# A change to a kernel

A Trainium2 kernel in Tile. Each change is traced through the code before it is run; then its result is given, and at the end why.

## The inputs

From the reference program:

~~~python
kernel_name = 'mk_xattn_seq_d1_seqx_r2_d3dc25'
_drawn_inputs = setup_inputs
def setup_inputs(seed: int=0):
    np.random.seed(seed)
    _w = jnp.asarray
    def _rec_inputs():
        import jax
        import jax.numpy as jnp
        _rk = jax.random.key(seed)
        x = -0.0003929 + 0.9999 * jax.random.normal(jax.random.fold_in(_rk, 1), (8, 512, 1024), jnp.float32)
        _lenS = 512 - jax.random.randint(jax.random.fold_in(_rk, 7), (8,), 0, max(1, 512 // 4) + 1, jnp.int32)
        _lenS2 = 512 - jax.random.randint(jax.random.fold_in(_rk, 8), (8,), 0, max(1, 512 // 4) + 1, jnp.int32)
        _ctx_2048P = jax.random.normal(jax.random.fold_in(_rk, 11), (8, 16, 1024), jnp.float32)
        _ctx_2048c = jax.random.dirichlet(jax.random.fold_in(_rk, 511), 0.3 * jnp.ones((16,), jnp.float32), (8, 512))
        _ctx_2048t = jnp.einsum('bsk,bkd->bsd', _ctx_2048c, _ctx_2048P)
        _ctx_2048t = _ctx_2048t * jax.lax.rsqrt(jnp.mean(jnp.square(_ctx_2048t)) + 1e-12) * 0.953939
        ctx_2048 = 2.81802e-05 + 1.00001 * (_ctx_2048t + 0.3 * jax.random.normal(jax.random.fold_in(_rk, 611), (8, 512, 1024), jnp.float32))
        return (x, ctx_2048)
    x, ctx_2048 = _rec_inputs()
    def _L0_xattn_setup():
        import jax, jax.numpy as jnp
        import numpy as np
        B, C1, C2, N = (8, 512, 512, 1024)
        D = C2 // 8
        key = jax.random.key(seed)
        ks = jax.random.split(key, 8)
        s1 = 1.0 / np.sqrt(C1)
        s2 = 1.0 / np.sqrt(C2)
        return {'x1': jax.random.normal(ks[0], (B, C1, N), jnp.float32), 'x2': jax.random.normal(ks[1], (B, C2, N), jnp.float32), 'Wq': jax.random.uniform(ks[2], (D, C1), jnp.float32, -s1, s1), 'bq': jax.random.uniform(ks[3], (D,), jnp.float32, -s1, s1), 'Wk': jax.random.uniform(ks[4], (D, C2), jnp.float32, -s2, s2), 'bk': jax.random.uniform(ks[5], (D,), jnp.float32, -s2, s2), 'Wv': jax.random.uniform(ks[6], (C1, C2), jnp.float32, -s2, s2), 'bv': jax.random.uniform(ks[7], (C1,), jnp.float32, -s2, s2)}
    _L0_xattn_all = _L0_xattn_setup()
    _L0_xattn_in = {k: v for k, v in _L0_xattn_all.items() if k in ('Wq', 'bq', 'Wk', 'bk', 'Wv', 'bv')}
    del _L0_xattn_all
    return {'x': x, 'ctx_2048': ctx_2048, 'L0_xattn_Wq': _L0_xattn_in['Wq'], 'L0_xattn_bq': _L0_xattn_in['bq'], 'L0_xattn_Wk': _L0_xattn_in['Wk'], 'L0_xattn_bk': _L0_xattn_in['bk'], 'L0_xattn_Wv': _L0_xattn_in['Wv'], 'L0_xattn_bv': _L0_xattn_in['bv']}
def setup_inputs(seed=0):
    import zlib
    import numpy as np
    out = dict(_drawn_inputs(seed))
    spreads = {}
    factors = {'L0_xattn_bq': 2.746, 'L0_xattn_bk': 8.0}
    for name, (base, spread) in spreads.items():
        noise = np.random.default_rng([zlib.crc32(name.encode()), seed]).standard_normal(out[name].shape)
        drawn = base * np.exp(spread * noise) if base else spread * noise
        out[name] = jnp.asarray(drawn.astype(out[name].dtype))
    for name, factor in factors.items():
        out[name] = (out[name] * factor).astype(out[name].dtype)
    return out
~~~

## The kernel

This version passes the check below. Parts that the changes do not touch are left out, as marked.

~~~python
from contextlib import ExitStack
import concourse.bass as bass
import concourse.tile as tile
from concourse import mybir
from concourse.bass import ts
from concourse.bass_isa import ReduceOp
from concourse._compat import with_exitstack
F32 = mybir.dt.float32
AF = mybir.ActivationFunctionType
ALU = mybir.AluOpType
@with_exitstack
def kernel_body(
# ... lines 13 to 22 left out
):
    nc = tc.nc
    P = 128
    B, C, N = x1.shape
    D = 64
    CT = C // P
    H = 512
    MH = N // P // 2
# ... lines 31 to 33 left out
    sb = ctx.enter_context(tc.tile_pool(name="sb", bufs=1))
# ... lines 35 to 75 left out
    class Batch:
        def __init__(self, b):
# ... lines 78 to 84 left out
            self.lent = b == B - 2 and not self.six
# ... lines 86 to 101 left out
    def copied_s4(s):
        s.a["S4"] = sb.tile([P, MH, C // 2], F32, tag="aS4", name=f"aS4_{s.b}")
        nc.scalar.mul(s.a["S4"], s.a["S2"], -1.0)
    def add_s4(s):
        nc.gpsimd.dma_start(s.a["S4"], x2T[s.b, 0, 1], accum_op=ALU.add)
# ... lines 107 to 109 left out
    def end_s1(s):
        nc.gpsimd.dma_start(s.a["S1"], x2T[s.b, 1, 0], accum_op=ALU.add)
# ... lines 112 to 117 left out
    def add_11(s, k):
        nc.gpsimd.dma_start(s.a[k], x2T[s.b, 0, 0], accum_op=ALU.add)
# ... lines 120 to 150 left out
    def scores(s, h, i, bank=None, parts=(slice(0, 512),)):
        if i == 0:
            s.e[h] = sb.tile([P, 2, MH, H], F32, tag=f"e{h}", name=f"e_{s.b}_{h}")
        e = s.e[h]
        name = f"{s.b}_{h}_{i}"
        ps = [
            ps_a.tile([P, H], F32, tag=f"{bank}{g}", name=f"ps_s{bank}{g}_{name}")
            if bank else ps_s.tile([P, H], F32, tag="s", name=f"ps_s{g}_{name}")
            for g in range(2)
        ]
        def score(n):
            for g, r in ((0, lo), (1, hi)):
                nc.tensor.matmul(
                    ps[g][:, n], s.k[r, ts(i, P)], s.q[r, ts(h, H)][:, n], start=True, stop=True
                )
        for n in parts:
            score(n)
        def copy(*halves):
            for g in halves or range(2):
                nc.scalar.copy(e[:, g, i, :], ps[g])
        copy.ps, copy.score = ps, score
        return copy
    def fold(s, h, i, kind, op):
        e = s.e[h]
        if i == 1:
            tag = "r" if (kind, s.b, h) == ("sum", 0, 0) else "fold"
            s.mx[h] = sb.tile([P, 2, H], F32, tag=tag, name=f"{kind}_{s.b}_{h}")
        f = s.mx[h]
        nc.vector.tensor_tensor(f, e[:, :, 0, :] if i == 1 else f, e[:, :, i, :], op)
    def folds(s, h, kind, op, to=MH):
        for i in range(1, to):
            fold(s, h, i, kind, op)
# ... lines 183 to 186 left out
    def highest(s, h, halves=True):
        if halves:
            fold_halves(s, h, ALU.max)
        s.top[h] = sb.tile([P, H], F32, tag="top", name=f"top_{s.b}_{h}", bufs=2)
        nc.gpsimd.partition_all_reduce(s.top[h], s.mx[h][:, 0, :], P, ReduceOp.max)
# ... lines 192 to 194 left out
    def total_0(s):
        s.mx[0] = f = sb.tile([P, 2, H], F32, tag="fold", name=f"sum_{s.b}_0")
        x, y = (s.inner[i, "m"].rearrange("q z k (p f) -> q z k p f", p=D) for i in (1, 2))
# ... lines 198 to 205 left out
    def sum_1(s):
        t = s.t["T3"]
        s.mx[1] = sb.tile([P, 2, H], F32, tag="fold", name=f"sum_{s.b}_1")
        nc.vector.tensor_tensor(s.mx[1], t[:, 0:2, :], t[:, 2:4, :], ALU.add)
        fold_halves(s, 1, ALU.add)
    def total_1(s):
        sum_1(s)
        reduce_total(s, 1)
# ... lines 214 to 223 left out
        to = row.rearrange("o (p f) -> (o p) f", p=P)
        if h == 0 and s.b > 1:
            nc.vector.tensor_tensor(few[:, 0, :], few[:, 0, :], few[:, 1, :], ALU.add)
            to = row.rearrange("o (z p f) -> (o p) z f", z=2, p=D)
        nc.vector.reciprocal(few, few)
        nc.gpsimd.dma_start(to, few)
    def spread(s, h):
        s.rden[h] = s.den[h]
        queue = nc.sync if s.b >= B - 2 else nc.gpsimd
        queue.dma_start(s.rden[h], s.row[h].broadcast_to([P, H]))
    def shares(s, h):
        invert(s, h)
        spread(s, h)
    def first_exponentials(s, g, i):
        e = s.e[0][:, g, i, :]
        nc.vector.tensor_tensor(e, e, s.top[0], ALU.subtract)
        nc.scalar.activation(e, e, AF.Exp)
    def lower(s, h, i):
        e = s.e[h][:, :, i, :]
        top = s.top[h].unsqueeze(1).to_broadcast([P, 2, H])
        nc.vector.tensor_tensor(e, e, top, ALU.subtract)
    def turn_top(s):
        nc.scalar.mul(s.top[0], s.top[0], -1.0)
    def lower_late(s):
        top = s.top[0].unsqueeze(1).to_broadcast([P, 2, H])
        nc.gpsimd.dma_start(s.e[0][:, :, 3, :], top, accum_op=ALU.add)
    def copy_22(s, j):
        if j == 0:
            s.y["22"] = sb.tile([P, 2, H], F32, tag="y22", name=f"y22_{s.b}")
        nc.scalar.copy(s.y["22"][:, j, :], s.bank["a", j])
    def lowers(s, h, of, to):
        for i in range(of, to):
            lower(s, h, i)
            yield
    def exponential(s, h, i):
        e = s.e[h][:, :, i, :]
        nc.scalar.activation(e, e, AF.Exp)
    def exponentials(s, h, i):
        lower(s, h, i)
        exponential(s, h, i)
    def right_sums(t, k):
        x, y, op = {
            "T1": ("12", "11", ALU.subtract),
            "T2": ("T1", "22", ALU.add),
            "T3": ("22", "12", ALU.add),
            "T2 of T3": ("T3", "11", ALU.subtract),
        }[k]
        nc.vector.tensor_tensor(t[k[:2]], t[x], t[y], op)
    def open_t(s):
# ... lines 273 to 276 left out
        s.t["T3"] = s.t["12"]
# ... lines 278 to 283 left out
    def add_t4(s):
        t4 = s.t["T4"]
        for i in (0, 2):
            nc.gpsimd.dma_start(t4[:, i : i + 2, :], s.t["T2"][:, i : i + 2, :], accum_op=ALU.add)
    def begin_t1(s, i):
        nc.scalar.mul(s.t["T1"][:, i : i + 2, :], s.t["22"][:, i : i + 2, :], -1.0)
    def end_t1(s):
        for i in (0, 2):
            nc.gpsimd.dma_start(
                s.t["T1"][:, i : i + 2, :], s.t["T2"][:, i : i + 2, :], accum_op=ALU.add
            )
    def sum_t3(s, i):
        t3 = s.t["T3"][:, i : i + 2, :]
        nc.gpsimd.dma_start(t3, s.t["22"][:, i : i + 2, :], accum_op=ALU.add)
    def copy_u6(s, j):
        if j == 0:
            s.tmp[6] = sb.tile([P, 2, H], F32, tag="u6", name=f"uy6_{s.b}")
# ... lines 301 to 307 stand in the diff
        for k, i in order if s.b == 0 else sorted(order):
            right_sums({n: v[:, i : i + 2, :] for n, v in s.t.items()}, k)
    def half_sums(s, part, *ks):
        for k in ks:
            right_sums({n: v[:, part, :] for n, v in s.t.items()}, k)
    def parts_6(s, k0):
        def part(j, k):
            nc.tensor.matmul(
                s.bank["a", j], s.a["S2"][:, k, ts(j, P)], s.t["T2"][:, k, :], start=False, stop=False, skip_group_check=True
            )
        if k0 == 0:
# ... lines 319 to 322 left out
        s.tmp[6] = sb.tile([P, 2, H], F32, tag="u6", name=f"uy6_{s.b}")
        for j in range(2):
            for k in (k0, k0 + 1):
                part(j, k)
            nc.scalar.copy(s.tmp[6][:, j, :], s.bank["a", j])
# ... lines 328 to 339 left out
    def sum_y(s, k):
        y = s.y
        if k == "T2":
            for n in ("T1", "T2", "T4"):
                y[n] = sb.tile([P, 2, H], F32, tag=f"y{n}", name=f"y{n}_{s.b}")
            nc.vector.tensor_tensor(y["T2"], y["11"], y["T3"], ALU.add)
        else:
            nc.vector.tensor_tensor(y[k], y["22" if k == "T1" else "21"], y["T2"], ALU.subtract)
# ... lines 348 to 351 left out
    MULT = {
# ... lines 353 to 355 left out
        7: ("S3", "T3", "c", True),
        5: ("S1", "T1", "a", False),
        3: ("S4", "22", "a", False),
        4: ("22", "T4", "c", False),
    }
    def o_bank(s, bank):
        return {"a": "c", "c": "a"}[bank] if s.b == B - 1 else bank
    def multiply(s, stage, i, left, right, n_k, hook=None, rows=range(2)):
# ... lines 364 to 369 left out
        for j in rows:
# ... lines 371 to 384 left out
            if i in (1, 6, 5):
                if j == 0:
                    s.tmp[i] = sb.tile([P, 2, H], F32, tag=f"u{i}", name=f"u{stage}{i}_{s.b}")
                nc.scalar.copy(s.tmp[i][:, j, :], ps)
# ... lines 389 to 399 left out
    LEFT = (
        ("S3", "11", "21", ALU.subtract),
        ("S2", "S3", "22", ALU.subtract),
        ("S1", "21", "22", ALU.add),
        ("S4", "12", "S2", ALU.add),
    )
    def weave(*streams):
        streams = list(streams)
        while streams:
            for stream in list(streams):
                if next(stream, "end") == "end":
                    streams.remove(stream)
# ... lines 412 to 418 left out
    LEFT_SUM = (
        ("S3", "21", "11", ALU.subtract),
        ("S2", "22", "S3", ALU.subtract),
        ("S1", "21", "22", ALU.subtract),
        ("S4", "12", "S2", ALU.subtract),
    )
    def left_stream(s, i, x, tag):
        v = {f"{p + 1}{q + 1}": x[:, ts(q, MH // 2), ts(p, P)] for p in range(2) for q in range(2)}
        sums = sb.tile([P, 4, MH // 2, P], F32, tag=tag, name=f"aI{i}_{s.b}")
        s.inner[i] = v
        for z, (k, x, y, op) in enumerate(LEFT_SUM if i in (1, 2) else LEFT):
            v[k] = sums[:, z]
            nc.vector.tensor_tensor(v[k], v[x], v[y], op)
            yield
    def inner_left(s, i, x, tag):
        weave(left_stream(s, i, x, tag))
    def right_stream(s, i, x, *tags):
        half = x.shape[1] // 2
        v = {f"{q + 1}{r + 1}": x[:, ts(q, half), ts(r, H // 2)] for q in range(2) for r in range(2)}
        last = 4 // len(tags)
        shape = [P, last, half, H // 2]
# ... lines 440 to 442 left out
        if i in (1, 2):
            for z, k in enumerate(("T1", "T2", "T4", "T3")):
                v[k] = sums[z // last][:, z % last]
            s.inner[i, "t"], s.inner[i, "m"] = v, sums[-1][:, last - 2 : last]
            sums_t = (
                ("T1", "12", "11", ALU.subtract),
                ("T3", "22", "12", ALU.add),
                ("T2", "T3", "11", ALU.subtract),
                ("T4", "21", "T2", ALU.subtract),
# ... lines 452 to 456 left out
        both, t2, t4 = sums[0][:, 0:2], sums[-1][:, last - 2], sums[-1][:, last - 1]
        part = x.rearrange("p (q k) (r n) -> p q k r n", q=2, r=2)
        nc.vector.tensor_tensor(
            both, part[:, :, :, 1, :], part[:, 0].rearrange("p k r n -> p r k n"), ALU.subtract
# ... lines 461 to 467 left out
    def inner_right(s, i, x, *tags):
        weave(right_stream(s, i, x, *tags))
# ... lines 470 to 499 left out
    def multiply_573(s):
        s.inner["o7"], s.inner["o3"] = inner_w["o7"], inner_w["o3"]
        a = [ps_a.tile([P, H], F32, tag=f"a{j}", name=f"ps_oa{j}_{s.b}_7") for j in range(2)]
        chain, third = inner_parts(s, "o7")
# ... lines 504 to 506 left out
        v = sb.tile([P, H], F32, tag="top", name=f"vo73_{s.b}", bufs=2)
# ... lines 508 to 530 left out
        for x in ORDER573:
# ... lines 532 to 546 left out
            elif x[0] == 4:
                part, k = divmod(x[1], 2)
                if x[1] == 2:
                    s.bank["last"] = last = ps_a.tile([P, H], F32, tag="c0", name="ps_last")
# ... lines 551 to 582 left out
    def copy_o6(s):
        s.tmp[6] = sb.tile([P, 2, H], F32, tag="u6", name=f"uo6_{s.b}")
# ... lines 585 to 590 left out
    def multiply_all_573(s, hook):
        s.inner["o7"], s.inner["o3"] = inner_w["o7"], inner_w["o3"]
        (a0, a1), copy = (s.bank["a", 0], s.bank["a", 1]), nc.scalar.copy
        chain_3 = ps_s.tile([P, H], F32, tag="s", name=f"ps_io3chain_{s.b}")[:, left]
        v = sb.tile([P, H], F32, tag="top", name=f"vo73_{s.b}", bufs=2)
        v7, v3 = v[:, left], v[:, right]
        u3 = s.tmp[3] = sb.tile([P, 2, H], F32, tag="r", name=f"uo3_{s.b}")
        inner_product(s, "o3", 1, chain_3, True, u3[:, 0, left])
        inner_product(s, "o3", 7, s.third, False, v3)
        inner_product(s, "o6", 3, a0[:, right], False)
        chain, third = inner_parts(s, "o7")
        copy(third, s.v6o)
# ... lines 603 to 605 left out
        u5 = s.tmp[5] = sb.tile([P, 2, H], F32, tag="u5", name=f"uo5_{s.b}")
        steps = {
            (7, 1): (chain, True, [c0[:, left]]),
            (7, 7): (third, False, [v7]),
            (7, 6): (chain, False, [c1[:, left]]),
            (7, 2): (c0[:, left], False, []),
            (7, 5): (chain, False, [c0[:, right], c1[:, right]]),
# ... lines 613 to 633 left out
        def complete(b1, v):
            b = b1.rearrange("p (a n) -> p a n", a=2)
            nc.vector.tensor_tensor(b, b, v.unsqueeze(1).to_broadcast([P, 2, H // 2]), ALU.add)
        s.complete = lambda: complete(c1, v7), lambda: complete(u3[:, 1, :], v3)
    def multiply_57(s, hook):
        s.inner["o7"] = inner_w["o7"]
        on, fresh = o_bank(s, "a"), o_bank(s, "c")
        bank = [ps_a.tile([P, H], F32, tag=f"{fresh}{j}", name=f"ps_o{fresh}{j}_{s.b}_7") for j in range(2)]
        s.bank[fresh, 0], s.bank[fresh, 1] = b0, b1 = bank
        chain, third = inner_parts(s, "o7")
        if s.one:
            v = sb.tile([P, H], F32, tag="top", name=f"vo7_{s.b}", bufs=2)[:, left]
        else:
            v = sb.tile([P, 2, H], F32, tag="aI3", name=f"vo7_{s.b}")[:, 0, left]
        s.tmp[5] = sb.tile([P, 2, H], F32, tag="u5", name=f"uo5_{s.b}")
        def plain(i, j, *ks):
            ps, (ka, kb) = s.bank[on, j], (("S1", "T1"), ("S4", "22"))[i == 3]
# ... lines 651 to 659 left out
            if i == 5 and 1 in ks:
                nc.scalar.copy(s.tmp[5][:, j, :], ps)
        plain(5, 0, 0, 1)
        inner_product(s, "o7", 1, chain, True, b0[:, left])
        inner_product(s, "o7", 7, third, True, v)
        hook(0)
        plain(5, 1, 0)
        inner_product(s, "o7", 6, chain, False, b1[:, left])
        hook(1)
        inner_product(s, "o7", 2, b0[:, left], False)
        plain(5, 1, 1)
        inner_product(s, "o7", 5, chain, False, b0[:, right])
        inner_product(s, "o7", 4, b1[:, left], False)
        nc.scalar.copy(b1[:, right], chain)
        plain(3, 0, 0)
        inner_product(s, "o7", 3, b0[:, right], False)
        plain(3, 0, 1)
        plain(3, 1, 0, 1)
        def complete():
            b = b1.rearrange("p (a n) -> p a n", a=2)
            nc.vector.tensor_tensor(b, b, v.unsqueeze(1).to_broadcast([P, 2, H // 2]), ALU.add)
        return complete
    def multiply_seeded(s, i, v_tag, hooks={}, bank=None):
        bank = bank or MULT[i][2]
        def fresh(j):
            s.bank[bank, j] = ps = ps_a.tile(
                [P, H], F32, tag=f"{bank}{j}", name=f"ps_y{bank}{j}_{s.b}_{i}"
            )
            return ps
        b0 = fresh(0)
        if s.six and i == 2:
            chain = ps_s.tile([P, H], F32, tag="s", name=f"ps_i{i}chain_{s.b}")[:, left]
            third = s.third
        else:
            chain, third = s.parts if s.six and i == 6 else inner_parts(s, i)
        if s.six and i == 1:
            s.third = third
            v = s.v1 = sb.tile([P, H // 2], F32, tag="v1", name=f"v1_{s.b}")
        elif v_tag == "top" or s.b == B - 1 and v_tag == "r":
            v = sb.tile([P, H], F32, tag="top", name=f"v{i}_{s.b}", bufs=2)[:, left]
        else:
            v = sb.tile([P, 2, H], F32, tag=v_tag, name=f"v{i}_{s.b}")[:, 0, left]
        seeded = s.six and i in (2, 6, 5)
        if seeded and i == 5:
            nc.scalar.copy(third, s.v6)
        def step(z, ps, opens, out=None, of=None):
            inner_product(s, i, z, ps, opens)
            if out is not None:
                nc.scalar.copy(out, of)
            if z in hooks:
                hooks[z]()
        step(1, chain, True, b0[:, left], chain)
        step(7, third, not seeded, v, third)
        if s.six and i == 6:
            s.v6 = v
        b1 = fresh(1)
        step(6, chain, False, b1[:, left], chain)
        step(2, b0[:, left], False)
        step(5, chain, False, b0[:, right], chain)
        step(4, b1[:, left], False, b1[:, right], chain)
        step(3, b0[:, right], False)
        def complete(b1=b1):
            b = b1.rearrange("p (a n) -> p a n", a=2)
            nc.vector.tensor_tensor(b, b, v.unsqueeze(1).to_broadcast([P, 2, H // 2]), ALU.add)
        return complete
# ... lines 725 to 727 left out
    ORDER41 = (
        (4, 1), ("o1", 7), ("o1", 1), (4, 7), (4, 6), ("o1", 6), (4, 2),
        ("o1", 2), ("o1", 4), ("o1", 5), (4, 5), ("o1", 3), (4, 4), (4, 3),
    )
    ORDER41_6 = (
        (4, 1), (4, 7), (4, 6), (4, 2, 0), ("o1", 7), ("o1", 1), (4, 2, 1), (4, 5, 0),
        ("o1", 6), ("o1", 2), (4, 5, 1), ("o1", 4), ("o1", 5), (4, 4), ("o1", 3), (4, 3),
    )
    ORDER41_7 = (
        (4, 1), (4, 7), ("o1", 7), ("o1", 1), (4, 6), ("o1", 6), ("o1", 2),
        (4, 2), (4, 5), ("o1", 4), ("o1", 5), (4, 4), ("o1", 3), (4, 3),
    )
    ORDER41_3 = (
        *ORDER41[:-2], (4, 4), ("o6", 1), (4, 3), ("o6", 6), ("o6", 7), ("o6", 2), ("o6", 4), ("o6", 5),
    )
    def multiply_41(s, hook=None):
        s.inner["o1"] = inner_w["o1"]
# ... lines 745 to 751 stand in the diff
            s.inner["o6"] = inner_w["o6"]
        to, grow = "ac" if last else "ca"
        c, a = (
            [ps_a.tile([P, H], F32, tag=f"{k}{j}", name=f"ps_o{k}{j}_{s.b}_1") for j in range(2)] for k in (to, grow)
        )
        a0, a1 = ([x[:, left], x[:, right]] for x in a)
        for j in range(2):
            s.bank["four", j], s.bank[to, j], s.bank[grow, j] = (four0, four1)[j], c[j], a[j]
        if last:
            v = sb.tile([P, H], F32, tag="top", name=f"v41_{s.b}", bufs=2)
        else:
            v = sb.tile([P, 2, H], F32, tag="r", name=f"v41_{s.b}")[:, 0]
        v4, v1, copy = v[:, left], v[:, right], nc.scalar.copy
        c0, c1, f0, f1 = ([x[:, left], x[:, right]] for x in (*c, four0, four1))
        if last:
# ... lines 767 to 773 stand in the diff
        else:
            chain, third = inner[0][:, left], inner[1][:, left]
            seeded = s.six and s.b < B - 2
            if seeded:
                nc.scalar.mul(third, s.v6, -1.0)
            steps = {
                (4, 1): (chain, True, [(f0[0], chain)]),
                (4, 7): (third, not seeded, [(v4, third)]),
                (4, 5): (chain, False, [(f0[1], chain)]),
                (4, 4): (f1[0], False, [(f1[1], chain)]),
            }
        steps |= {
            (4, 6): (chain, False, [(f1[0], chain)]),
            (4, 2): (f0[0], False, []),
            (4, 3): (f0[1], False, []),
            ("o1", 7): (c1[1], True, []),
            ("o1", 1): (c1[0], False, [(c0[0], c1[0]), (v1, c1[1])]),
            ("o1", 6): (c1[0], False, [(c1[1], c1[0])]),
            ("o1", 2): (c0[0], False, []),
            ("o1", 4): (c1[0], False, []),
            ("o1", 5): (c1[1], False, [(c0[1], c1[1])]),
            ("o1", 3): (c0[1], False, []),
        }
        def complete(b1, v):
            b = b1.rearrange("p (a n) -> p a n", a=2)
# ... lines 799 to 804 left out
        order = (ORDER41_6, ORDER41_7)[s.b - B + 2] if s.b >= B - 2 else ORDER41_3 if s.three else ORDER41
        for i, z, *ks in order:
# ... lines 807 to 813 left out
            elif (i, z) == ("o6", 7):
                s.third = third_6 = ps_s.tile([P, H], F32, tag="s", name=f"ps_io6third_{s.b}")[:, left]
                s.v6o = sb.tile([P, H // 2], F32, tag="aI3", name=f"vo6_{s.b}")
                steps["o6", 7] = (third_6, True, [(s.v6o, third_6)])
            ps, opens, copies = steps[i, z]
            n_k = s.inner[i]["11"].shape[1]
            ka, kb, _, _ = MULT[z]
            for k in ks or range(n_k):
                nc.tensor.matmul(
                    ps,
                    s.inner[i][ka][:, k, :],
                    s.inner[i, "t"][kb][:, k, :],
# ... lines 826 to 833 left out
            if (i, z) == ("o1", 3):
                complete(c[1], v1)
                if s.three:
# ... lines 837 to 842 left out
            elif (i, z) == ("o6", 1):
                copy(s.m1[:, 1, :], c[1])
        if s.six and not seeded:
            nc.vector.tensor_tensor(v4, v4, s.v6, ALU.subtract)
        complete(four1, v4)
    def join_67(s):
        nc.vector.tensor_tensor(s.tmp[6], s.tmp[6], s.tmp[7], ALU.add)
    def join_61(s):
        s.tmp[6] = sb.tile([P, 2, H], F32, tag="u6", name=f"uy6_{s.b}")
        for j in range(2):
            nc.vector.tensor_tensor(s.tmp[6][:, j, :], s.bank["a", j], s.tmp[1][:, j, :], ALU.add)
    def copy_7(s, j):
        if j == 0:
            s.tmp[7] = sb.tile([P, 2, H], F32, tag="u1", name=f"uy7_{s.b}")
        nc.scalar.mul(s.tmp[7][:, j, :], s.bank["c", j], -1.0)
    def evict_t3(s):
        s.y["T3"] = y = sb.tile([P, 2, H], F32, tag="y12", name=f"yT3_{s.b}")
        for j in range(2):
            nc.vector.tensor_tensor(
                y[:, j, :], s.tmp[7][:, j, :], s.bank["c", j], ALU.subtract
            )
    def scale_y(s, *ks):
        for k in ks:
            rden = s.rden[k in ("T3", "22")].unsqueeze(1).to_broadcast([P, 2, H])
            nc.vector.tensor_tensor(s.y[k], s.y[k], rden, ALU.mult)
    RESULT = {"11": ("c", 1), "22": ("c", 5), "12": ("a", None), "21": ("c", 6)}
    def evict_y(s, k):
        bank, add = RESULT[k]
# ... lines 871 to 875 left out
        for j in (1, 0) if bank == "four" and not s.three else range(2):
            if k == "21":
                nc.vector.tensor_tensor(y[:, j, :], s.tmp[add][:, j, :], s.bank[bank, j], ALU.subtract)
            else:
                nc.vector.tensor_tensor(y[:, j, :], s.bank[bank, j], s.tmp[add][:, j, :], ALU.add)
# ... lines 881 to 883 left out
    def add_x1(s, k):
        nc.gpsimd.dma_start(s.tmp[RESULT[k][1]], block(s, k, x1), accum_op=ALU.add)
    def with_x1(s, k, j):
        r, h = int(k[0]) - 1, int(k[1]) - 1
        x = s.x[:, 2 * r + j, ts(h, H)]
        nc.vector.tensor_tensor(x, x, s.tmp[6 if k == "21" else 5][:, j, :], ALU.add)
    def evict_o(s, k, hook=None, rows=range(2), between=None):
        bank, add = RESULT[k] if k != "11" else ("c" if s.one else "p", None)
        if k == "12" and s.three:
# ... lines 893 to 895 left out
        if s.b == B - 1 and k == "12":
# ... lines 897 to 900 left out
        if s.b == B - 1:
# ... lines 902 to 906 left out
        if add is None:
# ... lines 908 to 912 left out
        else:
            u = s.tmp[add]
            o = sb.tile([P, 2, H], F32, tag="y12", name=f"o{k}_{s.b}") if k == "21" else u
# ... lines 916 to 921 left out
        def leave():
            if k != "21":
                nc.gpsimd.dma_start(o, block(s, k, x1), accum_op=ALU.add)
            nc.sync.dma_start(block(s, k, out), o)
        if hook is None and k in ("12", "22"):
# ... lines 927 to 931 left out
            nc.vector.tensor_tensor(o, o, s.bank["last"][:, left], ALU.add)
# ... lines 933 to 1004 left out
        s.mx[0] = f = sb.tile([P, 2, H], F32, tag="fold", name=f"max_{s.b}_0")
# ... lines 1006 to 1022 left out
        highest(s, 0, halves=False)
# ... lines 1024 to 1056 left out
    def scores_and(n, h, i_bank, bank, project):
        for i in range(MH):
            scores(n, h, i, bank if i == i_bank else None)()
# ... lines 1060 to 1062 left out
    def period(s, n, nn, nnn):
        late = s.b >= 1
        five = late and n is not None
# ... lines 1066 to 1072 left out
        def next_queries():
            evict = queries(nn, None if s.six else "c0")
            load_x(nn, x2)
# ... lines 1076 to 1078 left out
        def next_keys():
            keys(nn)
            if nnn:
                load_x(nnn, x1)
        def scores_0(*sums):
            then = scores_and(n, 0, 1 + s.six, "c", next_queries if nn else nothing)
            if s.six:
                add_t4(s)
                if nn:
                    copy_u6(s, 0)
                    copy_u6(s, 1)
                    nc.gpsimd.dma_start(s.tmp[6], s.tmp[1], accum_op=ALU.add)
# ... lines 1091 to 1093 left out
                weave(folds(n, 0, "max", ALU.max), *sums, singly(*early))
                highest(n, 0)
            elif s.b:
                sums_7, = sums
                if s.b == 1:
                    weave(left_values("o3", "S4"), left_values("o6", "S2"))
                if nn is None:
                    next(sums_7)
                weave(sums_7, folds(n, 0, "max", ALU.max))
                highest(n, 0)
            return then
        def while_11(j):
            if five and j == 0 and nn:
                exponential(n, 0, 3)
        def while_57(j):
            if nn:
                exponential(n, 1, j)
            elif j == 0:
# ... lines 1112 to 1114 left out
        def while_41(x):
            if x == ("o1", 6):
                exponential(n, 0, 2)
                copy_yt4(s, 0)
            elif x == ("o1", 5):
                copy_yt4(s, 1)
        def while_573(x):
            i = {(7, 1): 0, (3, 6): 1, (3, 5): 2}.get(x)
            if i is not None:
# ... lines 1124 to 1126 left out
                elif i == 1:
                    sum_t3(n, 0)
# ... lines 1129 to 1136 left out
        if s.b == 0:
# ... lines 1138 to 1147 left out
            fold(s, 0, 3, "sum", ALU.add)
            weave(left_stream(s, 5, s.a["S1"], "i2"))
# ... lines 1150 to 1154 left out
            load_x(nn, x1)
# ... lines 1156 to 1158 left out
            sum_e(s, "T3")
            weave(right_stream(s, 5, s.t["T1"], "y21", "u5"))
            total_1(s)
# ... lines 1162 to 1164 left out
            shares(s, 0)
            weave(left_stream(s, 7, s.a["S3"], "yT4"), right_stream(s, 7, s.t["T3"], "yT1", "yT2"))
            complete_5 = multiply_seeded(s, 5, "r")
            value_sums("S4")
            weave(left_stream(s, 3, s.a["S4"], "aI3"), right_stream(s, 3, s.t["22"], "eT1"))
            complete_5()
            complete_7 = multiply_seeded(s, 7, "y12")
            fold(n, 0, 1, "max", ALU.max)
            complete_7()
            copy_7(s, 0)
            fold(n, 0, 2, "max", ALU.max)
            fold(n, 0, 3, "max", ALU.max)
            highest(n, 0)
            shares(s, 1)
            complete_3 = multiply_seeded(s, 3, "r", {7: lambda: copy_7(s, 1)}, "c")
            join_67(s)
            evict_y(s, "22")
            weave(left_values("o7", "21"))
            lower(n, 0, 0)
            lower(n, 0, 1)
            complete_3()
            evict_t3(s)
            weave(left_stream(s, 4, s.a["22"], "a12"), right_stream(s, 4, s.t["T4"], "eT2"))
            scale_y(s, "11", "T3", "22")
        else:
            complete_1 = multiply_seeded(s, 1, "y11", {
                4: lambda: copied_s4(s), 6: lambda: begin_t1(s, 2) if (s.six or s.lent) and s.b > 2 else None
            } if s.b > 1 else {2: lambda: exponential(s, 1, 3)})
            early = s.b > 1 and n is not None
            if not s.six:
                complete_1()
            sum_e(s, *(("T2 of T3",) if s.six or s.lent else ("T2",) if early else ("T1", "T2")))
            if s.six or s.lent:
                end_t1(s)
            sums_5 = (
                left_stream(s, 5, s.a["S1"], "i2"),
                right_stream(s, 5, s.t["T1"], *(("aI3", "y21") if s.six else ("yT1", "yT2") if s.lent else ("y21", "u1"))),
            )
            sums_7 = right_stream(s, 7, s.t["T3"], *(("y21", "u1") if s.lent else ("yT1", "yT2")))
            if s.lent:
# ... lines 1205 to 1215 stand in the diff
                for leave in s.leave:
                    leave()
            if n and not early:
                invert(s, 0)
            if s.b > 1 and not s.six:
                add_s4(s)
            if s.six:
                weave(left_stream(s, 6, s.a["S2"], "i2"), right_stream(s, 6, s.t["T2"], "yT2", "y21"))
            else:
                if s.b == 1:
                    weave(sums_5[0], left_values("o1", "11"))
                if n and nn is None:
                    next(sums_5[1])
                    weave(sums_5[0])
                weave(*sums_5)
            if n is None:
                invert(s, 0)
# ... lines 1233 to 1239 stand in the diff
            if n is None:
# ... lines 1241 to 1250 stand in the diff
                copy_t4(s, (0,))
                multiply_seeded(s, 6, "top", {6: lambda: copy_t4(s, (2,))})
            else:
                if n:
                    copy_t4(s)
                    add_t4(s)
                first(6)
            if s.six:
                weave(left_stream(s, 7, s.a["S3"], "yT4"), sums_7)
            else:
                if n:
                    weave(left_stream(s, 7, s.a["S3"], "yT4"))
                if s.b == 1:
                    sum_a(s, "S4")
                    total_1(s)
            if n:
                if nn is None:
                    spread(s, 0)
                evict_q = scores_0(*(sums_5 if s.six else (sums_7,)))
# ... lines 1270 to 1276 stand in the diff
                )
            else:
# ... lines 1279 to 1285 stand in the diff
                    leave()
            if n:
                sums_3 = right_stream(s, 3, s.t["22"], "eT2" if s.six else "eT1")
                if s.six:
                    if nn is None:
                        complete_7()
                    weave(left_stream(s, 3, s.a["S4"], "a12"))
                    if s.b > 1:
                        spread(s, 1)
                    else:
                        shares(s, 1)
                    if nn:
                        complete_7()
                    weave(sums_3)
                else:
                    next(sums_3)
                    if s.b == 1:
                        shares(s, 1)
                    weave(*([left_stream(s, 3, s.a["S4"], "aI3")] if nn else []), sums_3)
                if nn or not s.six:
# ... lines 1306 to 1311 stand in the diff
                    lower(n, 0, 1)
                complete_5 = multiply_seeded(s, 5, "yT4", {7: lambda: copy_7(s, 0), 6: lambda: copy_7(s, 1)}, "a")
                nc.gpsimd.dma_start(s.tmp[6], s.tmp[7], accum_op=ALU.add)
                complete_5()
                if nn is None:
                    lower(n, 0, 0)
# ... lines 1318 to 1327 stand in the diff
                lower(n, 0, 1)
            complete_3 = multiply_seeded(s, 3, "r", hooks, "c")
            if s.six:
                lower(n, 0, 2)
                turn_top(n)
# ... lines 1333 to 1344 stand in the diff
                weave(right_4)
            if n:
                weave(left_stream(s, 4, s.a["22"], "aI3" if s.six else "a12"), right_stream(s, 4, s.t["T4"], "eT1" if s.six else "eT2"))
            if s.six and s.b > 1:
                scale_y(s, "11")
                inner_right(s, "o1", s.y["11"], "i2")
            complete_3()
            evict_t3(s)
        if n:
            if s.b:
                load_a(n, "11")
            if nn is None:
                load_x(n, x1)
            if nn:
                scores_and(n, 1, 2, "a", nothing)
            else:
                scores(n, 1, 0)()
                scores(n, 1, 1)()
# ... lines 1363 to 1369 stand in the diff
                if s.b:
                    begin_s1(n)
                    end_s1(n)
                next_keys()
        if five and nn is None:
            scale_y(s, "T3")
            fold(n, 1, 1, "max", ALU.max)
            sum_y(s, "T2")
            fold(n, 1, 2, "max", ALU.max)
        elif s.three:
            scale_y(s, "T3")
            fold(n, 1, 1, "max", ALU.max)
            sum_y(s, "T2")
            fold(n, 1, 2, "max", ALU.max)
            fold(n, 1, 3, "max", ALU.max)
            inner_right(s, "o6", s.y["T2"], sb.tile([P, 4, 1, H // 2], F32, tag="u5", name=f"eIo6_{s.b}"))
            both = sb.tile([P, 2, 4, 1, H // 2], F32, tag="eT2", name=f"eIo37_{s.b}")
            inner_right(s, "o7", s.y["T3"], both[:, 1])
            scale_y(s, "22")
        elif five:
            scale_y(s, "11")
            weave(
                right_stream(s, "o1", s.y["11"], "i2"),
                in_turn(singly(lambda: scale_y(s, "T3")), folds(n, 1, "max", ALU.max, 2)),
            )
            sum_y(s, "T2")
            fold(n, 1, 2, "max", ALU.max)
            scale_y(s, "22")
        else:
            if late:
                scale_y(s, "T3", "22")
            sum_y(s, "T2")
            if s.b == 0:
                sum_y(s, "T1")
        hooks = {}
        if s.b == 0:
            hooks = {6: lambda: exponential(n, 0, 1)}
        if five:
            if s.three:
                products = multiply_41(s, while_41)
                next(products)
                inner_right(s, "o3", s.y["22"], both[:, 0])
                highest(n, 1)
# ... lines 1413 to 1419 stand in the diff
                next(products, None)
                if nn:
                    copy_yt4(s)
                if s.six:
                    exponential(n, 0, 2)
            if nn is None:
                begin_s1(n)
                end_s1(n)
        elif late:
            weave(multiply_41(s))
        else:
            complete_4 = multiply_seeded(s, 4, "r", hooks)
            copy_first(n, 0)
            complete_4()
            begin_s1(n)
            end_s1(n)
        if n:
            load_a(n, "12")
        if nn:
            load_a(nn, "21", "22")
        evict_y(s, "21")
        scale_y(s, "21")
        if five and nn:
            nc.gpsimd.dma_start(s.y["T4"], s.y["21"], accum_op=ALU.add)
        if n is None:
            sum_y(s, "T1")
        if five:
            if not s.three:
                next(sums_o7)
            if nn is None:
                scale_y(s, "22")
            if s.three:
                products = multiply_all_573(s, while_573)
                next(products)
                join_o6(s)
                copy_o6(s)
            sum_y(s, "T1")
            weave(
                in_turn(lowers(n, 0, MH if s.six else 2, MH), lowers(n, 1, 0, 2)),
                iter(()) if s.three else sums_o7,
# ... lines 1460 to 1463 left out
        if n is None:
            sum_y(s, "T4")
            inner_right(s, "o7", s.y["T3"], "eT1")
        if s.b == 0:
            second(1)
        if s.b == 0:
            exponentials(n, 0, 2)
            lower(n, 0, 3)
            add_tile(n, 0, 2)
            inner_right(s, "o7", s.y["T3"], "eT1")
            weave(folds(n, 1, "max", ALU.max))
            highest(n, 1)
            inner_left(n, 1, n.a["11"], "i2")
        if not s.three:
# ... lines 1478 to 1480 left out
        if five and not s.six:
# ... lines 1482 to 1484 left out
        elif n:
            add_x1(s, "21")
        else:
            nc.gpsimd.dma_start(s.x[:, 2:4, 0:H], s.tmp[6], accum_op=ALU.add)
# ... lines 1489 to 1493 left out
        if n:
            if five:
                sums_1 = left_stream(n, 1, n.a["11"], "i2")
                next(sums_1)
                weave(
                    sums_1,
                    singly(lambda: lower(n, 1, 2), lambda: lower(n, 1, 3) if nn else sum_y(s, "T4")),
                )
        if n is None:
            inner_right(s, "o3", s.y["22"], "eT2")
            multiply_573(s)
        elif s.three:
            weave(products)
            complete_7, complete_3 = s.complete
        elif late:
            complete_7 = multiply_57(s, while_57)
            if five:
                if nn is None:
                    exponential(n, 1, 1)
                exponential(n, 1, 2)
                if nn:
                    exponential(n, 1, 3)
                early_s2()
        else:
            complete_7 = multiply_57(s, lambda j: early_s2() if j else None)
            add_11(n, "S3")
            exponentials(n, 1, 0)
        if n is None:
            pass
        elif s.three:
            sums_2 = left_stream(n, 2, n.a["12"], "aI3")
            sums_n1 = right_stream(n, 1, n.e[0][:, 0], "yT2", "yT1")
            for stream in (sums_2, sums_n1, sums_2, sums_n1):
                next(stream)
        elif late:
            if s.six:
                sums_n1 = right_stream(n, 1, n.e[0][:, 0], "yT2", "yT1")
                next(sums_n1)
            complete_7()
        else:
            complete_7()
        if n:
            leave = evict_o(s, "22", between=complete_7 if s.three else None)
            if nn is None:
                lower(n, 1, 3)
        if five:
            if not s.three:
                open_t(n)
            if nn:
                if not n.six and not n.lent:
                    sum_e(n, "T1")
                if not s.three:
                    sum_t3(n, 0)
                sum_t3(n, 2)
                if n.six or n.lent:
                    begin_t1(n, 0)
                    if not s.three:
                        begin_t1(n, 2)
        if five and not n.six:
# ... lines 1553 to 1556 left out
        if n:
            if s.three:
                weave(sums_2)
                complete_3()
                weave(sums_n1)
                last = evict_o(s, "12")
                weave(right_stream(n, 2, n.e[0][:, 1], "eT4"))
            else:
                weave(
                    in_turn(
                        sums_n1 if s.six else right_stream(n, 1, n.e[0][:, 0], "yT1", "yT2"),
                        singly(*([lambda: lower(n, 1, 3)] if s.b == 0 else [])),
                        right_stream(n, 2, n.e[0][:, 1], "eT4"),
                    ),
                    left_stream(n, 2, n.a["12"], "aI3" if n.b > 1 else "aS4"),
                )
                last = evict_o(s, "12")
                if nn is None:
                    exponential(n, 1, 3)
            if five:
                negate(n, "S3")
                add_11(n, "S3")
            n.leave = [last, leave] if n.six else [last] if five else [leave, last]
            second(4)
            if five:
# ... lines 1582 to 1588 left out
    states = [Batch(b) for b in range(B)] + [None, None, None]
    with tc.manual_schedule():
        head(states[0])
        for b in range(B):
# ... lines 1593 to 1624 left out
~~~

## The check

Each version is built for the chip and then run in the instruction-level simulator with its race detector on. The run must end, and the outputs must be finite and agree with the reference within bounds. A version can fail by a data race, a semaphore race, a deadlock, NaN or inf, wrong values, a read of memory that it has not written, or a refusal by the build. The simulator fills memory that was never written with NaN and refuses most reads of bytes that still belong to an earlier tile. Tile gives a tile its slot at its first write; tiles of one tag take their slots in the order in which the code first writes them, while other ready work may be reordered; a deadlock over slots is found when the kernel is built.

## Change 1, to the kernel above

~~~diff
--- before.py
+++ after.py
@@ -301,7 +301,7 @@
         nc.scalar.copy(s.tmp[6][:, j, :], s.bank["a", j])
     def copy_u1(s, j):
         if j == 0:
-            s.tmp[1] = sb.tile([P, 2, H], F32, tag="y22" if s.six else "yT1", name=f"uy1_{s.b}")
+            s.tmp[1] = sb.tile([P, 2, H], F32, tag="y22" if s.six or s.b == B - 1 else "yT1", name=f"uy1_{s.b}")
         nc.scalar.copy(s.tmp[1][:, j, :], s.bank["a", j])
     def sum_e(s, *ks):
         order = [(k, i) for i in (0, 2) for k in ks]
@@ -745,7 +745,7 @@
         last = s.b == B - 1
         *inner, four0, four1 = (
             ps_s.tile([P, H], F32, tag="s", name=f"ps_i4{k}_{s.b}")
-            for k in (() if last else ("third", "chain") if s.three else ("chain", "third")) + ("b0", "b1")
+            for k in (("third",) if last else ("third", "chain") if s.three else ("chain", "third")) + ("b0", "b1")
         )
         if s.three:
             inner.reverse()
@@ -767,7 +767,7 @@
             chain = f0[1]
             steps = {
                 (4, 1): (chain, True, []),
-                (4, 7): (f0[0], False, [(v4, f0[0]), (f0[0], chain)]),
+                (4, 7): (inner[0][:, left], True, [(f0[0], chain), (v4, inner[0][:, left])]),
                 (4, 5): (chain, False, [(f1[1], chain)]),
                 (4, 4): (f1[0], False, []),
             }
@@ -1205,11 +1205,7 @@
                 sums_5, sums_7 = (sums_5[0], sums_7), sums_5[1]
             if not early:
                 sum_t3(s, 0)
-                if n:
-                    sum_t3(s, 2)
-                else:
-                    t3 = s.t["T3"][:, 2:4, :]
-                    nc.vector.tensor_tensor(t3, t3, s.t["22"][:, 2:4, :], ALU.add)
+                sum_t3(s, 2)
             if s.six:
                 add_s4(s)
             if n:
@@ -1233,7 +1229,7 @@
                 spread(s, 0)
                 weave(left_stream(s, 7, s.a["S3"], "yT4"))
             complete_2 = multiply_seeded(
-                s, 2, "yT1" if s.six else "y22", {
+                s, 2, "yT1" if s.six else "y22" if n else "top", {
                     7: lambda: begin_6(s) if s.six else None, 5: lambda: copy_u1(s, 0), 4: lambda: copy_u1(s, 1)
                 }
             )
@@ -1241,10 +1237,14 @@
                 copy_t4(s)
                 add_t4(s)
                 inner_left(s, 4, s.a["22"], "a12")
-            if s.b > 1:
+            if n is None:
+                weave(sums_7)
+            elif s.b > 1:
                 total_1(s)
             complete_2()
             evict_y(s, "11")
+            if n is None:
+                total_1(s)
             if early:
                 invert(s, 0)
             if s.six:
@@ -1270,7 +1270,7 @@
                 if nn:
                     spread(s, 0)
             if n is None:
-                weave(sums_7, left_stream(s, 3, s.a["S4"], "aI3"))
+                weave(left_stream(s, 3, s.a["S4"], "aI3"))
             if s.six:
                 complete_7 = multiply_seeded(
                     s, 7, "y12", {6: evict_q} if nn else {}
@@ -1279,7 +1279,7 @@
                 complete_5 = multiply_seeded(s, 5, "top", {6: evict_q} if five and nn else {}, "a")
             if not s.six:
                 complete_5()
-            if s.b > 1 and not s.six:
+            if n and s.b > 1 and not s.six:
                 shares(s, 1)
             if n is None:
                 for leave in s.leave:
@@ -1306,6 +1306,7 @@
                     lower(n, 0, 0)
             else:
                 inner_right(s, 3, s.t["22"], "eT1")
+                scale_y(s, "11")
             hooks = {}
             if s.six:
                 if nn:
@@ -1318,10 +1319,20 @@
                     lower(n, 0, 1)
                 hooks |= {1: lambda: copy_22(s, 0), 7: lambda: copy_22(s, 1)}
             else:
-                complete_7 = multiply_seeded(s, 7, "y12")
+                complete_7 = multiply_seeded(
+                    s, 7, "y12", {} if n else {6: lambda: copy_22(s, 0), 4: lambda: copy_22(s, 1)}
+                )
                 complete_7()
-                hooks[7] = lambda: copy_7(s, 1)
+                if n is None:
+                    shares(s, 1)
+                    inner_right(s, "o1", s.y["11"], "i2")
                 copy_7(s, 0)
+                if n:
+                    hooks[7] = lambda: copy_7(s, 1)
+                else:
+                    copy_7(s, 1)
+                    nc.gpsimd.dma_start(s.tmp[6], s.tmp[7], accum_op=ALU.add)
+                    nc.gpsimd.dma_start(s.y["22"], s.tmp[6], accum_op=ALU.add)
             if n:
                 hooks |= {6: lambda: exponential(n, 0, 0), 4: lambda: exponential(n, 0, 1)}
             if n and not s.six:
@@ -1333,12 +1344,9 @@
                 nc.gpsimd.dma_start(s.y["22"], s.tmp[6], accum_op=ALU.add)
                 lower_late(n)
             if n is None:
-                scale_y(s, "11")
-                inner_right(s, "o1", s.y["11"], "i2")
-            if n is None:
                 right_4 = right_stream(s, 4, s.t["T4"], "eT2")
                 next(right_4)
-            if not s.six:
+            if n and not s.six:
                 join_67(s)
                 evict_y(s, "22")
             if n is None:
@@ -1363,7 +1371,8 @@
                 third = scores(n, 1, 2, "a")
                 third(0)
                 scores(n, 1, 3)()
-                third(1)
+                if nn or not five:
+                    third(1)
             if s.b == 0:
                 exponential(n, 0, 0)
             if nn:
@@ -1413,7 +1422,7 @@
                 next(products, None)
             else:
                 fold(n, 1, 3, "max", ALU.max)
-                products = multiply_41(s)
+                products = multiply_41(s, None if nn else lambda x: third(1) if x == (4, 1) else None)
                 next(products)
                 highest(n, 1)
                 sums_o7 = right_stream(s, "o7", s.y["T3"], "eT2" if s.six else "eT1")
~~~

### Trace

1. The hunks, in order.
- a. `copy_u1`: for b = 7, `tmp[1]` moves from tag "yT1" to "y22".
- b. `multiply_41`, last batch: a third `ps_s` tile (tag "s") beside `four0` and `four1`.
- c. Last batch, step (4, 7): writes `inner[0][:, left]` with `opens` True, then copies `chain` to `f0[0]` and the new tile to `v4`.
- d. Last batch: the second half of T3 is summed by the accumulating DMA `sum_t3(s, 2)`, not by VectorE.
- e. Last batch: `v` of product 2 moves from "y22" to "top".
- f. Last batch: `weave(sums_7)` (tags "yT1", "yT2" unless `s.lent`) runs before `complete_2`; `total_1` runs after `evict_y(s, "11")`.
- g. `sums_7` leaves the later weave.
- h. `shares(s, 1)` is skipped here for the last batch.
- i. `scale_y(s, "11")` moves earlier for the last batch.
- j. Last batch: `copy_22` hooks in product 7, then `shares(s, 1)`, `inner_right(s, "o1", ...)`, both `copy_7`, two accumulating DMAs.
- k. The old scale and `inner_right` go; `join_67` and `evict_y(s, "22")` need `n`.
- l. `third(1)` is held back when `five` and no `nn` (b = 6).
- m. That `third(1)` becomes the hook of `multiply_41` at (4, 1).

2. Hunk l, who is affected. B = 8. For b = 6, n is batch 7 and nn is None, so `late` and `five` are True and `if nn or not five` is False. With P = 128 and N = 1024, MH = 4. `scores(n, 1, 0)()` allocates `n.e[1]`, shape [128, 2, 4, 512], tag "e1", and copies `e[:, 0:2, 0, :]`. i = 1 and i = 3 are copied whole. For i = 2, `third(0)` runs `nc.scalar.copy(e[:, 0, 2, :], ps[0])` only. `e[:, 1, 2, :]` stays unwritten until `third(1)`.

3. Who reads `e[:, 1, 2, :]` first? Directly after comes the block `if five and nn is None:`, true for b = 6:
- `scale_y(s, "T3")`
- `fold(n, 1, 1, "max", ALU.max)`, which reads `e[:, :, 0, :]` and `e[:, :, 1, :]`, both written
- `sum_y(s, "T2")`
- `fold(n, 1, 2, "max", ALU.max)`, which is `nc.vector.tensor_tensor(f, f, e[:, :, 2, :], op)`

The last covers g = 0 and g = 1 at i = 2. The diff does not move this block.

4. Where does `third(1)` now stand? In the `else` of `if s.three`: `fold(n, 1, 3, ...)`, then `products = multiply_41(s, ... third(1) if x == (4, 1) ...)`, then `next(products)`. For b = 6 the order is `ORDER41_6` (`s.b - B + 2` = 0), whose first entry is (4, 1). The hook fires there at the earliest, after both `fold(n, 1, 2)` and `fold(n, 1, 3)` have been traced. Tile draws dependencies from the order of the trace, so the fold is a read before the write, and the later copy is ordered behind it. The line that calls `hook` is left out. It cannot precede the call of `multiply_41`, so the finding does not depend on it.

5. Could b = 6 take the `s.three` branch instead? Its definition is left out. In that branch the hook is `while_41`, which never calls `third`, so `third(1)` would not run at all and the same fold in step 3 would read the same bytes. `multiply_41` also picks `ORDER41_6` for b = 6, since the test `s.b >= B - 2` stands ahead of `ORDER41_3`. Either way the read comes first.

6. What do those bytes hold? The pool `sb` has `bufs=1`, so tag "e1" has one slot. The tile `e_7_1` takes it at the copy for i = 0. Per partition the region g = 1, i = 2 starts at (1·4 + 2)·512·4 = 12288 bytes and spans 2048 bytes. It was last written under the name `e_6_1`, batch 6's tile, so the bytes are finite but belong to an earlier tile. The simulator refuses that read. Nothing orders the accesses wrongly: the fold waits for the copy of `third(0)`, a write that waits for the slot's earlier users through the release, so this is no race.

7. Does the build stop earlier over bank "a1"? `third` holds `ps_sa1_7_1_2` on tag "a1" until `third(1)` reads it. `multiply_41` for b = 6 has `to, grow = "ca"` and declares `a[1]` on tag "a1". A slot is given at first write. The steps printed for (4, 1) write `chain` and `f0[0]`, both `ps_s` tiles, and the "o1" steps write c0 and c1. `third(1)` on ScalarE follows the (4, 1) matmuls, which need only "s" slots freed by the copies of `scores` calls traced earlier. The first write of `a[1]` is in left-out lines; no printed write precedes the hook, and no cycle shows.

8. Hunks b and c. A batch that is not last holds four "s" tiles here (chain, third, b0, b1), so three fit. In (4, 1) `chain = f0[1]` opens with start True and clears the written-bits of the bank of `four0`. Before the change (4, 7) wrote `f0[0]` by matmul and set its bits, so the seed copied from `chain` was added to by (4, 2). Now (4, 7) writes the new bank, and `f0[0]` gets only a ScalarE copy. The Trainium skill, PSUM — Partial Sum Buffer, states that ScalarE writes leave the bits alone and that a matmul without the first flag overwrites where the bit is clear. Then (4, 2) with `opens` False would overwrite the seed: wrong values for batch 7. The start flag is formed in left-out lines, so this is likely, not proven. It is met later than step 6.

9. Hunks a, e, f. `tmp[1]` and `v` of product 2 would both have been "y22"; e moves `v` to "top" (`bufs=2`). `sums_7` writes "yT1" while `tmp[1]` is still unread, and a removes that clash. `total_1` writes tag "fold" and reads T3, complete after d. `reduce_total` now follows `complete_2()`, which is the last reader of `v`.

10. Hunks d, i, j, k. The accumulating DMAs issue from GpSimd with SBUF operands, which is legal. `scale_y(s, "11")` reads `rden[0]`, set by `spread(s, 0)` before product 2. `copy_22` takes slot "y22" after `tmp[1]` has been read; its readers past `evict_y(s, "11")` are partly left out. It reads `bank["a", j]` of product 5, finished by `complete_5()`. `tmp[6] += tmp[7]` matches `join_67`. `y["22"] += tmp[6]` reads what the first DMA wrote, and Tile places that wait. Both `copy_7` precede `fresh` on bank "c" in product 3.

11. Weighing. The fold at i = 2 for batch 7, in period b = 6, reads `e[:, 1, 2, :]` before `third(1)` on every schedule, and the bytes are those of `e_6_1`. It precedes the possible lost seed of step 8, which falls in period b = 7 and shows only at the comparison. No slot cycle follows from the printed lines. The run is expected to stop at that read.

Verdict before the run: it reads memory that it has not written, or goes out of bounds (chance of passing: 4 in 100).

### Result

The version read memory that it had not written, or went out of bounds.

~~~text
RuntimeError: Attempt to read data for sbuf tensor e_7_1_3923 (id: 498) accessed memory that's potentially conflicting with
  - e_6_1_3369 (line 153, id: 428)
~~~

## Trying a fix

Steps 3, 4 and 6 found it: `fold(n, 1, 2, "max", ALU.max)` in period 6 reads `e_7_1` before `third(1)` fills g = 1, i = 2, so the bytes still belong to `e_6_1`. The copy must precede that fold. The patch also mends step 8's lost seed.

~~~diff
--- before.py
+++ after.py
@@ -746,5 +746,5 @@
         *inner, four0, four1 = (
             ps_s.tile([P, H], F32, tag="s", name=f"ps_i4{k}_{s.b}")
-            for k in (("third",) if last else ("third", "chain") if s.three else ("chain", "third")) + ("b0", "b1")
+            for k in (() if last else ("third", "chain") if s.three else ("chain", "third")) + ("b0", "b1")
         )
         if s.three:
@@ -768,5 +768,5 @@
             steps = {
                 (4, 1): (chain, True, []),
-                (4, 7): (inner[0][:, left], True, [(f0[0], chain), (v4, inner[0][:, left])]),
+                (4, 7): (f0[0], False, [(v4, f0[0]), (f0[0], chain)]),
                 (4, 5): (chain, False, [(f1[1], chain)]),
                 (4, 4): (f1[0], False, []),
@@ -1385,4 +1385,5 @@
             fold(n, 1, 1, "max", ALU.max)
             sum_y(s, "T2")
+            third(1)
             fold(n, 1, 2, "max", ALU.max)
         elif s.three:
@@ -1423,5 +1424,5 @@
             else:
                 fold(n, 1, 3, "max", ALU.max)
-                products = multiply_41(s, None if nn else lambda x: third(1) if x == (4, 1) else None)
+                products = multiply_41(s)
                 next(products)
                 highest(n, 1)
~~~

The copy stays held back past `scale_y`, the first fold and `sum_y`, yet fills the bytes before their first read, and bank "a1" is freed before `multiply_41`. Step (4, 7) again sets the written-bits of `f0[0]` before the seed is copied there, so (4, 2) adds to it. No tile is added. The remaining risk lies in the reordered last batch, whose left-out readers and "top" slots the first fault may have hidden. Chance of passing: 72 in 100.

The patched version passed the check.

The run confirms that the version with all four edits passes in the simulator; it was not run on a chip. The patch cures the read by copying both halves before the fold. It gives up part of the change: the hook at (4, 1), hence `third(1)` beside `multiply_41`, and the separate bank for (4, 7). Delaying i = 3 and its fold instead might keep a hook; the point at which the hook fires lies in left-out lines. The seed edits were not tested alone, and their need rests on left-out start flags.

## Why change 1 failed

The rule comes from the check: the simulator refuses most reads of bytes that still belong to an earlier tile, and with `bufs=1` a tile inherits its slot's old bytes wherever it has not been written itself. In the original kernel the unconditional `third(1)` stood before the fold and protected it.

On a chip (not run) the maximum would miss 128 of 1024 keys and take stale values instead. `lower` subtracts the same `top` from every score before Exp, so the shift likely cancels; the overflow guard is weakened. Part of the normalising code is left out, so harm is unsettled.

The trace in hindsight. Steps 3 and 4 decided it: the fold at i = 2 is traced before the hook that runs `third(1)`. The message confirms the tiles of step 6, and the run shows that the build found no slot cycle (step 7). Steps 4, 5, 7, 8, 9 and 10 touched left-out lines; the finding needed none of those lines. The possible second fault, the seed in `f0[0]` overwritten by (4, 2) (step 8), stays unproven: the failing run stopped before it, the start flag is formed in left-out lines, and the patched version restores `(4, 7): (f0[0], False, ...)` and drops the "third" tile, so no run tested it.

To carry over. When a write is deferred, for example a PSUM-to-SBUF copy moved into a hook of a later product, list every read of its destination slice that is traced between the old place and the new one, including reads such as `e[:, :, i, :]` that span both halves.
